# A change to a kernel

A Trainium2 kernel in raw Bass. Each change is traced through the code before it is run; then its result is given, and at the end why.

## The inputs

From the reference program:

~~~python
kernel_name = 'mk_macaron_d1_jaxref_r8_4761d8'
_drawn_inputs = setup_inputs
def setup_inputs(seed: int=0):
    np.random.seed(seed)
    _w = jnp.asarray
    def _L0_attn_setup():
        import jax, jax.numpy as jnp
        import numpy as np
        B, S, D = (2, 256, 256)
        H = 16
        HD = D // H
        key = jax.random.key(seed)
        ks = jax.random.split(key, 6)
        s = 1.0 / np.sqrt(D)
        return {'inputs': jax.random.normal(ks[0], (B, S, D), dtype=jnp.float32), 'w_q': jax.random.normal(ks[1], (D, D), dtype=jnp.float32) * s, 'w_k': jax.random.normal(ks[2], (D, D), dtype=jnp.float32) * s, 'w_v': jax.random.normal(ks[3], (D, D), dtype=jnp.float32) * s, 'w_o': jax.random.normal(ks[4], (D, D), dtype=jnp.float32) * s, 'b_o': jax.random.normal(ks[5], (D,), dtype=jnp.float32) * 0.02}
    _L0_attn_in = _L0_attn_setup()
    def _L0_ffn_setup():
        import jax, jax.numpy as jnp
        import numpy as np
        NUM_EXPERTS = 8
        TOP_K = 2
        key = jax.random.key(seed)
        ks = jax.random.split(key, 5)
        B, L, D, H = (2, 256, 256, 512)
        return {'layer_input': jax.random.normal(ks[0], (B, L, D), jnp.float32), 'router_weight': jax.random.normal(ks[1], (NUM_EXPERTS, D), jnp.float32) * 0.02, 'w_in': jax.random.normal(ks[2], (NUM_EXPERTS, 2 * H, D), jnp.float32) * 0.02, 'w_out': jax.random.normal(ks[3], (NUM_EXPERTS, D, H), jnp.float32) * 0.02, 'bias': jax.random.normal(ks[4], (D,), jnp.float32) * 0.02}
    _L0_ffn_in = _L0_ffn_setup()
    _d = {'L0_attn_inputs': _L0_attn_in['inputs'], 'L0_attn_w_q': _L0_attn_in['w_q'], 'L0_attn_w_k': _L0_attn_in['w_k'], 'L0_attn_w_v': _L0_attn_in['w_v'], 'L0_attn_w_o': _L0_attn_in['w_o'], 'L0_attn_b_o': _L0_attn_in['b_o'], 'L0_ffn_router_weight': _L0_ffn_in['router_weight'], 'L0_ffn_w_in': _L0_ffn_in['w_in'], 'L0_ffn_w_out': _L0_ffn_in['w_out'], 'L0_ffn_bias': _L0_ffn_in['bias']}
    _x0 = _d['L0_attn_inputs']
    _d['L0_attn_inputs'] = jax.random.normal(jax.random.fold_in(jax.random.key(seed), 1), (4, 256, 256), dtype=_x0.dtype)
    del _x0
    return _d
def setup_inputs(seed=0):
    import zlib
    import numpy as np
    out = dict(_drawn_inputs(seed))
    spreads = {}
    factors = {'L0_attn_b_o': 2.732,
     'L0_ffn_router_weight': 3.912,
     'L0_ffn_w_in': 3.387,
     'L0_ffn_w_out': 3.394}
    for name, (base, spread) in spreads.items():
        noise = np.random.default_rng([zlib.crc32(name.encode()), seed]).standard_normal(out[name].shape)
        drawn = base * np.exp(spread * noise) if base else spread * noise
        out[name] = jnp.asarray(drawn.astype(out[name].dtype))
    for name, factor in factors.items():
        out[name] = (out[name] * factor).astype(out[name].dtype)
    return out
~~~

## The kernel

This version passes the check below. Parts that the changes do not touch are left out, as marked.

~~~python
from contextlib import ExitStack
import numpy as np
import concourse.bass as bass
from concourse import mybir
ALU = mybir.AluOpType
ACT = mybir.ActivationFunctionType
F32 = mybir.dt.float32
F16 = mybir.dt.float16
BF16 = mybir.dt.bfloat16
I32 = mybir.dt.int32
U32 = mybir.dt.uint32
F32R = mybir.dt.float32r
AX_X = mybir.AxisListType.X
P = 128
BATCH, SEQ, D = 4, 256, 256
T = BATCH * SEQ
TILES = T // P
DK = D // P
E, TOPK, H = 8, 2, 512
HK = H // P
HEADS, HD = 16, 16
HPC = P // HD
HPAIRS = HEADS // 2
CPAIRS = HPC // 2
SLAG = 2
BLOCKS = (TOPK * T + E * (P - 1)) // P
EVEN, ODD = (BLOCKS + 1) // 2, BLOCKS // 2
LAST = 2
SCATTERED = BLOCKS - LAST
S_EVEN, S_ODD = (SCATTERED + 1) // 2, SCATTERED // 2
ACC_BANK = (5, 7, 3, 2)
PE_ROWS = (((1, 1), (2, 1), (3, 1), (3, 0)), ((1, 1), (2, 1), (3, 1)))
DVE_ROWS = tuple(tuple((i, k) for i in range(T // P // 2) for k in range(TOPK) if (i, k) not in rows) for rows in PE_ROWS)
PAIRS = TOPK * TILES
NEG = -1.0e30
AHEAD = 4
TURN_AFTER = 5
FULL = TOPK * T // P
PEELED = 3
LOOPED = (BLOCKS - 2 - PEELED) // 2
AFTER = PEELED + 2 * LOOPED
STAGES = 3
CONSTS = 20
IDENT_CONSTS = 3
KSLOTS = 2
P_SCALE = 2.0 ** 15
VBANK = (3, 4, 5, 6, 5, 6, 5, 6)
VALUES = {1: (0, 4), 3: (4, 6), 4: (6, 8)}
THIRDS = {3: (0, 4), 4: (4, 6), 5: (6, 8)}
VSLOTS = 4
LBANK = (3, 2)
CHUNK_STEP = (0, 3)
SUM_STEP, OUT_STEP = 5, 6
POOL_LEAD = 1
WARM_START, WARM_RANKS, WARM_PLAN, WARM_GATED = 12, (0, 6), (8, 6), (0, 0)
TPAIRS = TILES // 2
EPS = 1e-5
def build(nc, x_in, wq_in, wk_in, wv_in, wo_in, bo_in, wr_in, win_in, wout_in, bias_in, out):
    with ExitStack() as ctx:
        def sb(name, shape, dt=F32):
            return ctx.enter_context(nc.sbuf_tensor(name, shape, dt))
        def sem(name):
            return ctx.enter_context(nc.semaphore(name))
        bank = [ctx.enter_context(nc.psum_tensor(f"bank{i}", [P, 512], F32)) for i in range(8)]
        gate_dram = nc.dram_tensor("gate_scratch", (TOPK * T, 1), F32, kind="Internal").ap()
        xn_dram = nc.dram_tensor("xn_scratch", (T, D), F32, kind="Internal").ap()
        y_dram = nc.dram_tensor("y_scratch", (TOPK * T + BLOCKS * P, D), F32, kind="Internal").ap()
        w_hi = sb("w_hi", [P, E, DK, 2 * H], F32R)
        w_lo = sb("w_lo", [P, E, DK, 2 * H], F32R)
        with ExitStack() as room:
            slot_hot = [room.enter_context(nc.sbuf_tensor(f"slot_hot{k}", [P, TILES, P], F32R)) for k in range(LAST)]
        with ExitStack() as room:
            def room_sb(name, shape, dt=F32):
                return room.enter_context(nc.sbuf_tensor(name, shape, dt))
            wq, wk, wv, wo = [room_sb(name, [P, DK, D]) for name in ("wq", "wk", "wv", "wo")]
            v = room_sb("v", [P, TILES, HEADS, 3 * HD], BF16)
            v_rest = [room_sb(f"v_rest{u}", [P, HEADS, HD]) for u in range(VSLOTS)]
            with ExitStack() as inner_room:
                k_head = [inner_room.enter_context(nc.sbuf_tensor(f"k_head{u}", [P, 2, 2, SEQ], F32R)) for u in range(KSLOTS)]
            xnT_late = room_sb("xnT_late", [P, DK, T])
        w_out = sb("w_out", [P, E, HK, D])
        ctxT = wv
        xT_hi = [sb(f"xT_hi{u}", [P, DK, P], F32R) for u in range(2)]
        xT_lo = [sb(f"xT_lo{u}", [P, DK, P], F32R) for u in range(2)]
        q_hi, q_lo = xT_hi, xT_lo
        with ExitStack() as room:
            pT_hi = [room_sb(f"pT_hi{u}", [P, 3, P], F16) for u in range(4)]
            pT_lo = [room_sb(f"pT_lo{u}", [P, 3, P], F16) for u in range(4)]
            ctxv = room_sb("ctxv", [P, 2, HEADS, HD])
            room_sb("xnT_place", [P, DK, T])
            probs = [room_sb(f"probs{u}", [P, 2, 3, P]) for u in range(2)]
            k_hi = room_sb("k_hi", [P, DK, SEQ], F32R)
            k_lo = room_sb("k_lo", [P, DK, SEQ], F32R)
        with ExitStack() as room:
            room_sb("block_place", [P, 2 * 2 * D + 2 * H])
            gT_hi = room_sb("gT_hi", [P, HK, P], F32R)
            gT_lo = room_sb("gT_lo", [P, HK, P], F32R)
            wo_hi = [room_sb(f"wo_hi{u}", [P, HK, D], F32R) for u in range(2)]
            wo_lo = room_sb("wo_lo", [P, HK, D], F32R)
            gated_last = [room_sb(f"gated_last{part}", [P, D], F32R) for part in range(2)]
        with ExitStack() as room:
            gated_before = [room_sb("gated_before0", [P, D], F32R), room_sb("y_place", [P, D]),
# ... lines 103 to 140 left out
        before = sb("before", [P, P], F16)
        ones = sb("ones", [P, P], F16)
        col = sb("col", [P, P])
        block_edge = sb("block_edge", [P, E])
# ... lines 145 to 189 left out
        row_sum = placed[:, :, :, :].rearrange("p k i e -> p (k i e)")\
            .rearrange("p (b q h) -> p b q h", b=BATCH, q=2)
        inv_sum = sb("inv_sum", [P, 2, HEADS])
        x_loaded = [sem(f"x_loaded{i}") for i in range(TPAIRS)]
# ... lines 194 to 271 left out
        pv_done = sem("pv_done")
        inv_ready = sem("inv_ready")
        ctx_summed = sem("ctx_summed")
# ... lines 275 to 277 left out
        o_done = sem("o_done")
        attn_added = sem("attn_added")
        stats_done = sem("stats_done")
        block = ctx.enter_context(nc.Block())
        def after_first(f, j, n):
            return f or not isinstance(j, int) or j >= n
        def y_bank(j):
            return 1 if isinstance(j, int) and j == BLOCKS - 1 else 6
        def reach(eng, signal, count):
            if not isinstance(count, int) or count > 0:
                eng.wait_ge(signal, count)
        def sweep(eng, step):
            step(0, False, True)
            with eng.Fori(1, BATCH) as b:
                step(b, True, True)
            step(BATCH, True, False)
        def divide(eng, b):
            eng.wait_ge(inv_ready, b)
            eng.wait_ge(ctx_summed, b * 2)
            for qt in range(2):
                ins = eng.tensor_tensor(ctxv[:, qt, :, :], ctxv[:, qt, :, :],
                                        bc(inv_sum[:, qt, :], 2, [P, HEADS, HD]), ALU.mult)
            ins.then_inc(ctx_ready, 1)
        def bc(ap, axis, shape):
            return ap.unsqueeze(axis).to_broadcast(shape)
        x_rows = x_in.rearrange("b (j p) d -> p (b j) d", p=P)
# ... lines 304 to 313 left out
            def load_w_out(e):
                sp.dma_start(w_out[:, e, :, :], wout_in[e].rearrange("(k p) n -> p k n", p=P)).then_inc(wout_loaded[e], 16)
            def pass_on_w_out(f, experts=range(E)):
                for e in experts:
                    sp.wait_ge(wout_loaded[e], 16 * (f + 1))
                    sp.sem_inc(wout_ready)
            def split(e):
                sp.wait_ge(w_hi_ready, e + 1)
                sp.wait_ge(w_lo_front, e + 1)
                sp.wait_ge(w_lo_back, e + 1)
# ... lines 324 to 369 left out
        def _(pool):
            steps = [0]
            def then(ins):
                steps[0] += 1
                ins.then_inc(const_step, 1)
                pool.wait_ge(const_step, steps[0])
            def iota(t, pattern, base, mult):
                then(pool.iota(t, pattern, base=base, channel_multiplier=mult, allow_small_or_imprecise_dtypes=True))
            def select(t, pattern, base, mult, op, fill):
                then(pool.affine_select(out=t, in_=t, pattern=pattern, compare_op=op, fill=fill, base=base,
                                        channel_multiplier=mult))
            def inverse_root(phase, first=0, pairs=1):
                pool.wait_ge(var_ready, TPAIRS * phase + first + pairs)
                some = slice(2 * first, 2 * (first + pairs))
                pool.tensor_tensor(rstd[:, some], var_eps[:, some], minus_half[:, some], ALU.pow).then_inc(rstd_ready, pairs)
            then(pool.memset(ones[:, :], 1.0))
            then(pool.memset(ident[:, :], 0.0))
            select(ident[:, :], [[-1, P]], 0, 1, ALU.not_equal, 1.0)
# ... lines 388 to 410 left out
            def split_back(e):
                pool.wait_ge(w_hi_ready, e + 1)
                pool.tensor_tensor(w_lo[:, e, 1, :], stage[e % STAGES][:, 1, :], w_hi[:, e, 1, :].bitcast(F32),
                                   ALU.subtract).then_inc(w_lo_back, 1)
            def add_bias(phase, b):
                pool.wait_ge(xn_ready, TILES * (phase + 1))
                pool.tensor_tensor(x[:, :, :], x[:, :, :], bc(b[:, :], 1, [P, TILES, D]), ALU.add)\
                    .then_inc(bias_added, 1)
            def gather(f, j):
# ... lines 420 to 449 left out
            def ffn(f):
                if f == 0:
                    for e in range(TURN_AFTER):
                        split_back(e)
                pool.wait_ge(plan_ready, f + 1)
                pool.wait_ge(xn_stored, 16 * (f + 1))
                if f:
                    for i in range(TPAIRS):
                        pool.wait_ge(y_loaded[i], 16 * TOPK)
                for j in range(AHEAD):
                    if f == 0 and j == 2:
                        split_back(TURN_AFTER)
                    elif f == 0 and j == 3:
                        for e in range(TURN_AFTER + 1, E):
                            split_back(e)
                    gather(f, j)
                zero_rows(f)
                for j in range(SCATTERED):
                    if j + AHEAD < BLOCKS:
                        gather(f, j + AHEAD)
                    scatter(f, j)
                    if j == 6:
                        if f == 0:
                            pool.wait_ge(bias_loaded, 32)
                            then(pool.tensor_scalar(bias_half[:, :], bias_half[:, :], 0.5, None, ALU.mult))
                        add_bias(2 * f, bias_half)
                    elif j == SCATTERED // 2:
                        gather_gates(f)
                    elif j == SCATTERED // 2 + 2:
                        pool.wait_ge(gates_gathered, 16 * LAST * (f + 1))
                        pool.tensor_tensor(slot_gate[:, :], slot_gate[:, :], live[:, :], ALU.mult).then_inc(slot_gate_ready, 1)
                    half = j - (SCATTERED - 2 * LAST)
                    if half >= 0:
                        mark_tokens(f, half // 2, half % 2)
# ... lines 484 to 501 left out
            def step(b, old, new):
                for s in range(HPAIRS):
                    if old if s < SLAG else new:
                        mask_keys(b, s)
                    if old and new and s == SUM_STEP + POOL_LEAD:
                        divide(pool, b)
                    if s in THIRDS and not old:
                        for t in range(*THIRDS[s]):
                            pool.wait_ge(v_second_ready, t + 1)
                            pool.tensor_tensor(v[:, t, :, 2 * HD:3 * HD], v_rest[t % VSLOTS][:, :, :], v[:, t, :, HD:2 * HD],
                                               ALU.subtract).then_inc(v_ready, 1)
# ... lines 513 to 517 left out
        def _(act):
            def turn_out(phase, pairs=range(TPAIRS)):
                to = xnT_late if phase == 2 else xnT
                for pair in pairs:
                    act.wait_ge(xnT_in_psum, 4 * phase + pair + 1)
                    act.activation(to[:, :, pair * 256:(pair + 1) * 256],
                                   bank[pair % 2][:, :].rearrange("p (k t) -> p k t", k=DK), ACT.Copy)\
                        .then_inc(xnT_ready, 1)
            def scale_rows(f):
                for i, k in PE_ROWS[f]:
                    act.wait_ge(y_loaded[i], 16 * TOPK * (f + 1))
                    for t in (2 * i, 2 * i + 1):
                        ins = act.activation(y_in[:, t, k, :], y_in[:, t, k, :], ACT.Copy, scale=gate[:, k, t:t + 1])
                    ins.then_inc(y_scaled, 1)
            def split_front(e):
                act.wait_ge(stage_loaded[e % STAGES], 16 * (e // STAGES + 1))
                act.activation(w_hi[:, e, :, :], stage[e % STAGES][:, :, :], ACT.Copy).then_inc(w_hi_ready, 1)
# ... lines 535 to 558 left out
            def copy_y(f, j, u, scatters_before):
                act.wait_ge(y_done, f * BLOCKS + j + 1)
                if not isinstance(scatters_before, int) or scatters_before:
                    act.wait_ge(scattered[u], scatters_before * 16)
                if isinstance(j, int) and j == 1:
                    act.wait_ge(rows_zeroed, 16 * LAST * (f + 1))
                act.activation(y[u][:, :], bank[6][:, 0:D], ACT.Copy).then_inc(y_copied, 1)
            def gate_y(f, j):
                act.wait_ge(y_done, f * BLOCKS + j + 1)
                act.wait_ge(slot_gate_ready, f + 1)
                k = j - SCATTERED
                act.activation(gated_rows[k][0][:, :], bank[y_bank(j)][:, 0:D], ACT.Copy, scale=slot_gate[:, k:k + 1])\
                    .then_inc(gated_hi_ready, 1)
            def ffn(f):
                if f == 0:
                    turn_out(0, range(TPAIRS - 1))
                    split_front(0)
                act.wait_ge(xn_ready, TILES * (2 * f + 1))
                act.dma_start(xn_rows, (xn_late if f else xn)[:, :, :]).then_inc(xn_stored, 16)
                turn_out(2 * f, (TPAIRS - 1,))
                if f == 0:
                    for e in range(1, STAGES):
                        split_front(e)
                act.wait_ge(gap_ready, f + 1)
                act.activation(e1[:, :], gap[:, :], ACT.Exp).then_inc(e1_ready, 1)
                act.activation(unread[:, :], gap[:, :], ACT.Silu)
                base = (S_EVEN * f, S_ODD * f)
                if f == 0:
                    for e in range(STAGES, TURN_AFTER + 1):
                        split_front(e)
                copy_xT(f, 0, 0)
                if f == 0:
                    for e in range(TURN_AFTER + 1, E):
                        split_front(e)
                silu(f, 0, 0)
                copy_xT(f, 1, 1)
                act.wait_ge(plan_ready, f + 1)
                split_out(f, 0, 0)
                def body(j, u, of_parity, silu_next=True, copy_next=True):
                    if silu_next:
                        silu(f, j + 1, 1 - u)
                    copy_gT(f, j)
                    if silu_next:
                        split_out(f, j + 1, 1 - u)
                    if copy_next:
                        copy_xT(f, j + 2, u)
                    if isinstance(j, int) and j >= SCATTERED:
                        gate_y(f, j)
                    else:
                        copy_y(f, j, u, of_parity + base[u])
                for j in range(PEELED):
                    body(j, j % 2, j // 2)
                with act.Fori(0, LOOPED) as i:
                    for u in range(2):
                        body(i * 2 + (PEELED + u), (PEELED + u) % 2, i + (PEELED + u) // 2)
                for j in range(AFTER, BLOCKS):
                    body(j, j % 2, j // 2, j + 1 < BLOCKS, j + 2 < BLOCKS)
            ffn(0)
            scale_rows(0)
            act.activation(e1[:, :], gap[:, :], ACT.Exp)
            turn_out(1)
            act.wait_ge(x_added, TILES)
            def chunk(b, c):
                act.wait_ge(qk_done, b * DK + (c + 1))
                reach(act, head_scored, b * HPAIRS + (CPAIRS * (c + 1) - HPAIRS))
                act.activation(k_hi[:, c, :], bank[7][:, SEQ:2 * SEQ], ACT.Copy).then_inc(k_hi_ready, 1)
                act.activation(q_hi[c][:, :, :], bank[7][:, 0:SEQ].rearrange("p (q t) -> p q t", q=2), ACT.Copy,
                               scale=1.0 / SEQ ** 0.5).then_inc(qk_hi_ready, 1)
            def exps(b, s, tail):
                g = b * HPAIRS + (s - SLAG)
                p, u = (s - SLAG) % HPAIRS, s % 2
                batch = b if s >= SLAG else b - 1
                if tail:
                    act.wait_ge(tail_max_done, g + 1)
                    reach(act, probsT_done, g * 2 - 2)
                    for hh in range(2):
                        h = 2 * p + hh
                        act.activation(probs[u][:, hh, 1:3, :],
                                       bank[u][:, hh * SEQ:(hh + 1) * SEQ].rearrange("p (k t) -> p k t", k=2), ACT.Exp,
                                       bias=neg_max[u][:, 1, hh:hh + 1],
                                       accum_out=row_sum[:, bass.ds(batch, 1), 1, h:h + 1]).then_inc(tail_probs_ready, 1)
                    return
                act.wait_ge(head_max_done, g + 1)
                for hh in range(2):
                    h = 2 * p + hh
                    act.activation(probs[u][:, hh, 0, :], bank[2][:, P * hh:P * (hh + 1)], ACT.Exp,
                                   bias=neg_max[u][:, 0, hh:hh + 1],
                                   accum_out=row_sum[:, bass.ds(batch, 1), 0, h:h + 1]).then_inc(head_probs_ready, 1)
            def high(b, s):
                g = b * HPAIRS + (s - SLAG - 1)
                for hh in range(2):
                    act.wait_ge(probsT_done, g * 2 + (hh + 1))
                    reach(act, pv_done, g * 2 + (hh - 3))
                    act.activation(pT_hi[(s - 1) % 2 * 2 + hh][:, :, :],
                                   bank[3 + hh][:, 0:3 * P].rearrange("p (k t) -> p k t", k=3),
                                   ACT.Copy, scale=P_SCALE).then_inc(pT_hi_ready, 1)
            def step(b, old, new):
                for s in range(HPAIRS):
                    if not new and s == SUM_STEP:
                        turn_out(2, range(TPAIRS - 2))
                    if old and s == OUT_STEP:
                        act.wait_ge(ctxT_done, b)
                        act.activation(ctxT[:, :, :], bank[7][:, :].rearrange("p (k t) -> p k t", k=DK), ACT.Copy,
                                       scale=1.0 / P_SCALE).then_inc(ctxT_ready, 1)
                        if not new:
                            turn_out(2, (TPAIRS - 2,))
                    if old if s < SLAG else new:
                        exps(b, s, True)
                    if new and s in CHUNK_STEP:
                        chunk(b, CHUNK_STEP.index(s))
                    if old if s < SLAG else new:
                        exps(b, s, False)
                    if s in VALUES and not old:
                        first, last = VALUES[s]
                        for t in range(first, last + 1):
                            if t < last:
                                act.wait_ge(v_done, t + 1)
                                act.activation(v[:, t, :, 0:HD],
                                               bank[VBANK[t]][:, 0:D].rearrange("p (h d) -> p h d", h=HEADS),
                                               ACT.Copy).then_inc(v_first_ready, 1)
                            if t > first:
                                act.wait_ge(v_rest_ready, t)
                                act.activation(v[:, t - 1, :, HD:2 * HD], v_rest[(t - 1) % VSLOTS][:, :, :], ACT.Copy)\
                                    .then_inc(v_second_ready, 1)
                    if old if s < SLAG + 1 else new:
                        high(b, s)
            sweep(act, step)
            ffn(1)
            scale_rows(1)
        @block.vector
        def _(dve):
            steps = [0]
            def mark(ins):
                steps[0] += 1
                ins.then_inc(route_step, 1)
                return steps[0]
            def then(ins):
                dve.wait_ge(route_step, mark(ins))
            def measure(phase, i):
                two = slice(2 * i, 2 * i + 2)
                if phase == 0:
                    dve.wait_ge(x_loaded[i], 16)
                dve.bn_stats(stats[:, 2 * i, :], x[:, 2 * i, :])
                then(dve.bn_stats(stats[:, 2 * i + 1, :], x[:, 2 * i + 1, :]))
                dve.bn_aggr(mv[:, 2 * i, :], stats[:, 2 * i, :])
                then(dve.bn_aggr(mv[:, 2 * i + 1, :], stats[:, 2 * i + 1, :]))
                dve.tensor_scalar(var_eps[:, two], mv[:, two, 1], EPS, None, ALU.add).then_inc(var_ready, 1)
            def scale(phase, i):
                to = xn_late if phase == 2 else xn
                dve.wait_ge(rstd_ready, TPAIRS * phase + i + 1)
                for t in (2 * i, 2 * i + 1):
                    dve.tensor_scalar(to[:, t, :], x[:, t, :], mv[:, t, 0:1], rstd[:, t:t + 1], ALU.subtract, ALU.mult)\
                        .then_inc(xn_ready, 1)
            def normalise(phase):
                for i in range(TPAIRS + 1):
                    if i < TPAIRS:
                        measure(phase, i)
                    if i >= 1:
                        scale(phase, i - 1)
            def split_low(e):
                dve.wait_ge(w_hi_ready, e + 1)
                dve.tensor_tensor(w_lo[:, e, 0, :], stage[e % STAGES][:, 0, :], w_hi[:, e, 0, :].bitcast(F32),
                                  ALU.subtract).then_inc(w_lo_front, 1)
            def route(f):
# ... lines 723 to 747 left out
                dve.wait_ge(ranks_done, f + 1)
                placed_at = mark(dve.tensor_tensor(placed[:, :, :, :], choice[:, :, :, :], bc(ranks, 1, both), ALU.mult))
                over_at = mark(dve.tensor_tensor(over_edge[:, :, :], bc(bank[6][:, 0:E], 2, [P, E, E]),
                                                 bc(block_edge[:, :], 1, [P, E, E]), ALU.is_gt))
                dve.wait_ge(route_step, placed_at)
                rank_at = mark(dve.tensor_reduce(rank[:, :].rearrange("p (k i) -> p k i", k=TOPK), placed[:, :, :, :],
# ... lines 754 to 759 left out
                over_at = mark(dve.tensor_tensor(over_edge[:, :, :], expert_before[:, :, :],
                                                 bc(n_blocks[:, :], 1, [P, E, E]), ALU.mult))
                dve.wait_ge(route_step, rank_at)
                dve.tensor_scalar(blk_i[:, :], rank_i[:, :], P.bit_length() - 1, None, ALU.logical_shift_right)
# ... lines 764 to 766 left out
                def one_hot_rows(q):
                    shape = [P, q.stop - q.start, P]
                    return mark(dve.tensor_tensor(row_hot[:, q, :], bc(row_i[:, q], 2, shape), bc(col[:, :], 1, shape),
                                                  ALU.is_equal))
                dve.wait_ge(route_step, row_at)
# ... lines 772 to 786 left out
                dve.wait_ge(route_step, end_at)
                past_at = mark(dve.tensor_tensor(past[:, :, :], bc(end_block[:, :], 1, [P, BLOCKS, E]),
                                                 bc(block_no[:, :], 2, [P, BLOCKS, E]), ALU.is_le))
                dve.wait_ge(route_step, block_at)
                then(dve.tensor_tensor(blk_hot[:, :, :], bc(block_of[:, :], 2, [P, PAIRS, BLOCKS]),
                                       bc(block_no[:, :], 1, [P, PAIRS, BLOCKS]), ALU.is_equal))
                dve.tensor_tensor(blk_pair[:, :, :], blk_hot[:, :, :], bc(pair_id[:, :], 2, [P, PAIRS, BLOCKS]), ALU.mult)\
                    .then_inc(hot_ready, 1)
                dve.wait_ge(route_step, past_at)
# ... lines 796 to 815 left out
                each = [P, LAST, TILES]
                then(dve.tensor_tensor(slot_token[:, :, :], bc(gather_row[:, SCATTERED:BLOCKS], 2, each),
                                       bc(tile_edge[:, :], 1, each), ALU.subtract))
                dve.tensor_tensor(gate_row[:, :], gate_p[:, :], gate_q[:, :], ALU.bitwise_or).then_inc(slots_ready, 1)
            def copy_xT_low(f, j, u):
# ... lines 821 to 825 left out
            def expert(j):
                return dve.value_load(block_expert[0:1, bass.ds(j, 1)], min_val=0, max_val=E - 1)
# ... lines 828 to 833 left out
            def copy_gT_low(f, j):
                dve.wait_ge(gT_hi_ready, f * BLOCKS + j + 1)
                dve.tensor_tensor(gT_lo[:, :, :], bank[4][:, :].rearrange("p (c t) -> p c t", c=HK),
                                  gT_hi[:, :, :].bitcast(F32), ALU.subtract).then_inc(gT_lo_ready, 1)
# ... lines 838 to 864 left out
            def settle_all(f):
                settle(f, 0)
                for i in range(TPAIRS):
# ... lines 868 to 876 left out
                    if f == 0:
# ... lines 878 to 881 left out
                        if i >= 1:
                            scale(1, i - 1)
                        dve.wait_ge(route_step, measured)
                        dve.tensor_scalar(var_eps[:, two], mv[:, two, 1], EPS, None, ALU.add).then_inc(var_ready, 1)
                if f == 0:
                    scale(1, TPAIRS - 1)
            def ffn(f):
                route(f)
                if f == 0:
                    split_low(TURN_AFTER)
                copy_xT_low(f, 0, 0)
                if f == 0:
                    for e in range(TURN_AFTER + 1, E):
                        split_low(e)
                copy_xT_low(f, 1, 1)
                first = expert(0)
                gated(f, 0, 0)
                split_out_low(f, 0, 0, first)
                def body(j, u, gate_next=True, copy_next=True):
                    if gate_next:
                        e = expert(j + 1)
                    copy_gT_low(f, j)
                    if copy_next:
                        copy_xT_low(f, j + 2, u)
                    if gate_next:
                        gated(f, j + 1, 1 - u)
                        split_out_low(f, j + 1, 1 - u, e)
                for j in range(PEELED):
                    body(j, j % 2)
                with dve.Fori(0, LOOPED) as i:
                    for u in range(2):
                        body(i * 2 + (PEELED + u), (PEELED + u) % 2)
                for j in range(AFTER, BLOCKS):
                    body(j, j % 2, j + 1 < BLOCKS, j + 2 < BLOCKS)
                gate_y_low(f, SCATTERED)
                dve.wait_ge(bias_added, 2 * f + 1)
                add_rows(f, 0, 0)
                gate_y_low(f, SCATTERED + 1)
                add_rows(f, 0, 1)
                add_rows(f, 1, 0)
                settle_all(f)
# ... lines 923 to 925 left out
            def chunk(b, c):
                dve.wait_ge(qk_hi_ready, b * DK + (c + 1))
                dve.tensor_tensor(k_lo[:, c, :], bank[7][:, SEQ:2 * SEQ], k_hi[:, c, :].bitcast(F32), ALU.subtract)\
                    .then_inc(k_lo_ready, 1)
                dve.scalar_tensor_tensor(q_lo[c][:, :, :], bank[7][:, 0:SEQ].rearrange("p (q t) -> p q t", q=2),
                                         1.0 / SEQ ** 0.5, q_hi[c][:, :, :].bitcast(F32),
                                         ALU.mult, ALU.subtract).then_inc(qk_ready, 1)
            def maxima(b, s, tail):
                g = b * HPAIRS + (s - SLAG)
                u = s % 2
                if tail:
                    dve.wait_ge(tail_scored, g + 1)
                    reach(dve, tail_probs_ready, g * 2 - 2)
                    dve.tensor_reduce(neg_max[u][:, 1, :], bank[u][:, :].rearrange("p (h k) -> p h k", h=2),
                                      AX_X, ALU.max, negate=True).then_inc(tail_max_done, 1)
                else:
                    dve.wait_ge(head_scored, g + 1)
                    dve.tensor_reduce(neg_max[u][:, 0, :], bank[2][:, 0:2 * P].rearrange("p (h k) -> p h k", h=2),
                                      AX_X, ALU.max, negate=True).then_inc(head_max_done, 1)
            def low(b, s):
                g = b * HPAIRS + (s - SLAG - 2)
                for hh in range(2):
                    u = s % 2 * 2 + hh
                    dve.wait_ge(pT_hi_ready, g * 2 + (hh + 1))
                    dve.scalar_tensor_tensor(pT_lo[u][:, :, :], bank[3 + hh][:, 0:3 * P].rearrange("p (k t) -> p k t", k=3),
                                             P_SCALE, pT_hi[u][:, :, :], ALU.mult, ALU.subtract).then_inc(pT_lo_ready, 1)
            def add_up(b):
                sums = row_sum[:, bass.ds(b - 1, 1), :, :].rearrange("p o q h -> p (o q) h")
                dve.wait_ge(pv_done, b * HEADS)
                for qt in range(2):
                    dve.tensor_reduce(ctxv[:, qt, :, :], bank[5 + qt][:, :].rearrange("p (h w d) -> p h d w", w=2, d=HD),
                                      AX_X, ALU.add).then_inc(ctx_summed, 1)
                dve.reciprocal(inv_sum[:, :, :], sums).then_inc(inv_ready, 1)
            def add_attention(b):
                dve.wait_ge(o_done, b)
                rows = x[:, bass.ds(b * 2 - 2, 2), :]
                dve.tensor_tensor(rows, rows, bank[7][:, :].rearrange("p (q d) -> p q d", q=2), ALU.add)\
                    .then_inc(attn_added, 1)
            def measure_batch(b):
                dve.wait_ge(attn_added, b + 2)
                for t in (2 * b, 2 * b + 1):
                    ins = dve.bn_stats(stats[:, t, :], x[:, t, :])
                ins.then_inc(stats_done, 1)
            def sum_up(first, pairs):
                dve.wait_ge(stats_done, first + pairs)
                tiles = slice(2 * first, 2 * (first + pairs))
                for t in range(2 * first, 2 * (first + pairs)):
                    ins = dve.bn_aggr(mv[:, t, :], stats[:, t, :])
                then(ins)
                dve.tensor_scalar(var_eps[:, tiles], mv[:, tiles, 1], EPS, None, ALU.add).then_inc(var_ready, pairs)
            def step(b, old, new):
                for s in range(HPAIRS):
                    if old and s == SUM_STEP:
                        add_up(b)
                    if old if s < SLAG else new:
                        maxima(b, s, True)
                    if s in CHUNK_STEP and (old if s < SLAG + 2 else new):
                        low(b, s)
                    if old if s < SLAG else new:
                        maxima(b, s, False)
                    if new and s in CHUNK_STEP:
                        chunk(b, CHUNK_STEP.index(s))
                    if not new and s == 0:
                        measure_batch(0)
                    if not new and s == 1:
                        measure_batch(1)
                        measure_batch(2)
                        sum_up(0, TPAIRS - 1)
                    if not new and s == SUM_STEP:
                        divide(dve, b)
                        scale(2, 2)
                    if s not in CHUNK_STEP and (old if s < SLAG + 2 else new):
                        low(b, s)
                    if not new and s in (2, 3):
                        scale(2, s - 2)
                    if s in VALUES and not old:
                        for t in range(*VALUES[s]):
                            dve.wait_ge(v_first_ready, t + 1)
                            reach(dve, v_ready, t + 1 - VSLOTS)
                            dve.tensor_tensor(v_rest[t % VSLOTS][:, :, :],
                                              bank[VBANK[t]][:, 0:D].rearrange("p (h d) -> p h d", h=HEADS),
                                              v[:, t, :, 0:HD], ALU.subtract).then_inc(v_rest_ready, 1)
                    if s == OUT_STEP + 1:
                        if old:
                            add_attention(b)
                        else:
                            dve.sem_inc(attn_added, 1)
            sweep(dve, step)
            measure_batch(BATCH - 1)
            sum_up(TPAIRS - 1, 1)
            scale(2, TPAIRS - 1)
            ffn(1)
        @block.tensor
        def _(pe):
            def warm(n):
                for _ in range(n):
                    pe.matmul(bank[5][:, :], ones[:, :], bc(ones[:, :], 1, [P, 512 // P, P]), start=True, stop=True)
            def turn(phase, pairs=range(TPAIRS)):
                source = xn_late if phase == 2 else xn
                for pair in pairs:
                    pe.wait_ge(xn_ready, TILES * phase + 2 * pair + 2)
                    if pair >= 2:
                        pe.wait_ge(xnT_ready, 4 * phase + pair - 1)
                    for k in range(DK):
                        for i in range(2):
                            at = k * 256 + i * P
                            last = pe.transpose(bank[pair % 2][:, at:at + P], source[:, 2 * pair + i, k * P:(k + 1) * P],
                                                ident[:, :])
                    last.then_inc(xnT_in_psum, 1)
            def score_experts(f, pairs):
                source = xnT_late if f else xnT
                for pair in pairs:
                    pe.wait_ge(xnT_ready, 8 * f + pair + 1)
                    for i in (2 * pair, 2 * pair + 1):
                        for k in range(DK):
                            last = pe.matmul(bank[LBANK[pair == TPAIRS - 1]][:, i * E:(i + 1) * E], source[:, k, i * P:(i + 1) * P], wr[:, k, :],
                                             start=(k == 0), stop=(k == DK - 1))
                    if pair >= TPAIRS - 2:
                        last.then_inc(logits_done, 1)
            def route(f):
                pe.wait_ge(chosen_ready, f + 1)
                pe.wait_ge(const_step, CONSTS)
                flat = chosen[:, :, :].rearrange("p i e -> p (i e)")
                pe.matmul(bank[4][:, 0:TILES * E], before[:, :], flat, start=True, stop=False, skip_group_check=True)
                for i in range(TILES - 1):
                    left = TILES - 1 - i
                    pe.matmul(bank[4][:, (i + 1) * E:TILES * E].rearrange("p (i e) -> p i e", e=E), ones[:, :],
                              bc(chosen[:, i, :], 1, [P, left, E]), start=False, stop=(left == 1), skip_group_check=True)
                for i in range(TILES):
                    last = pe.matmul(bank[6][:, 0:E], ones[:, :], chosen[:, i, :], start=(i == 0), stop=(i == TILES - 1))
                last.then_inc(ranks_done, 1)
                warm(WARM_RANKS[f])
                pe.wait_ge(hot_ready, f + 1)
                for q in range(PAIRS):
                    last = pe.matmul(bank[7][:, 0:BLOCKS], row_hot[:, q, :], blk_pair[:, q, :], start=(q == 0),
                                     stop=(q == PAIRS - 1))
                last.then_inc(pairs_done, 1)
            def turn_block(f, j, u, gathers):
                pe.wait_ge(gathered[u], gathers * 16)
                if after_first(f, j, 1):
                    pe.wait_ge(xT_lo_ready, f * BLOCKS + j)
                for k in range(DK):
                    last = pe.transpose(bank[5][:, k * P:(k + 1) * P], xb[u][:, k * P:(k + 1) * P], ident[:, :])
                last.then_inc(xT_in_psum, 1)
            def expert(j):
                return pe.value_load(block_expert[0:1, bass.ds(j, 1)], min_val=0, max_val=E - 1)
# ... lines 1072 to 1096 left out
            def combine(f, j, u):
                pe.wait_ge(gT_hi_ready, f * BLOCKS + j + 1)
                if not isinstance(j, int) or 0 < j <= SCATTERED:
                    pe.wait_ge(y_copied, f * SCATTERED + j)
                for part, (tok, wts, ready) in enumerate(((gT_hi, wo_hi[u], wo_hi_ready), (gT_hi, wo_lo, wo_lo_ready),
# ... lines 1102 to 1107 left out
            def spread(f, j):
# ... lines 1109 to 1112 left out
                for i in range(TPAIRS):
                    for t in (2 * i, 2 * i + 1):
                        for part, rows in enumerate(gated_rows[k]):
                            last = pe.matmul(acc(t), slot_hot[k][:, t, :], rows[:, :], start=(k == 0 and part == 0 and t % 2 == 0),
                                             stop=(last_of[i] and part == 1 and t % 2 == 1), skip_group_check=True)
                    if last_of[i]:
                        last.then_inc(spread_done, 1)
            def acc(t):
                return bank[ACC_BANK[t // 2]][:, t % 2 * D:(t % 2 + 1) * D]
            def add_scaled(f):
                for n, (i, k) in enumerate(PE_ROWS[f]):
                    pe.wait_ge(y_scaled, f * len(PE_ROWS[0]) + n + 1)
                    last_of = all(pair != i for pair, _ in PE_ROWS[f][n + 1:])
                    for t in (2 * i, 2 * i + 1):
                        last = pe.matmul(acc(t), ident[:, :], y_in[:, t, k, :], start=False, stop=(last_of and t % 2 == 1),
                                         skip_group_check=True)
                    if last_of:
                        last.then_inc(spread_done, 1)
            def ffn(f):
                if f == 0:
                    for pair in range(TPAIRS):
                        turn(0, (pair,))
                        if pair == 0:
                            pe.wait_ge(router_loaded, 16)
                        else:
                            score_experts(0, (pair - 1,))
                else:
                    turn(2, (TPAIRS - 1,))
                score_experts(f, (TPAIRS - 1,))
                route(f)
                pe.wait_ge(plan_ready, f + 1)
                warm(WARM_PLAN[f])
                base = (EVEN * f, ODD * f)
                turn_block(f, 0, 0, base[0] + 1)
                first = expert(0)
                project(f, 0, 0, 0, first)
                project(f, 0, 0, 1, first)
                second = expert(1)
                turn_block(f, 1, 1, base[1] + 1)
                project(f, 1, 1, 0, second)
                warm(WARM_GATED[f])
                turn_gated(f, 0, 0)
                project(f, 1, 1, 1, second)
                def body(j, u, of_parity, gated_next=True, block_next=True):
                    if block_next:
                        e = expert(j + 2)
                        turn_block(f, j + 2, u, of_parity + (base[u] + 2))
                    combine(f, j, u)
                    if block_next:
                        project(f, j + 2, u, 0, e)
                    if gated_next:
                        turn_gated(f, j + 1, 1 - u)
                    if block_next:
                        project(f, j + 2, u, 1, e)
                for j in range(PEELED):
                    body(j, j % 2, j // 2)
                with pe.Fori(0, LOOPED) as i:
                    for u in range(2):
                        body(i * 2 + (PEELED + u), (PEELED + u) % 2, i + (PEELED + u) // 2)
                for j in range(AFTER, BLOCKS):
                    body(j, j % 2, j // 2, j + 1 < BLOCKS, j + 2 < BLOCKS)
                for j in range(SCATTERED, BLOCKS):
                    spread(f, j)
                add_scaled(f)
            pe.wait_ge(const_step, IDENT_CONSTS)
            warm(WARM_START)
            ffn(0)
            turn(1)
            pe.wait_ge(attn_w_loaded, 64)
            pe.wait_ge(xnT_ready, 8)
            def chunk(b, c):
                if c:
                    pe.wait_ge(qk_ready, b * DK + c)
                else:
                    reach(pe, attn_added, b)
                for w, to in ((wq, 0), (wk, SEQ)):
                    for k in range(DK):
                        last = pe.matmul(bank[7][:, to:to + SEQ], w[:, k, c * P:(c + 1) * P], xnT[:, k, bass.ds(b * SEQ, SEQ)],
                                         start=(k == 0), stop=(k == DK - 1))
                last.then_inc(qk_done, 1)
# ... lines 1193 to 1199 left out
            def scores(b, s, tail):
                g = b * HPAIRS + (s - SLAG)
                c, u = (s - SLAG) % HPAIRS // CPAIRS, s % 2
                keys = k_head[s % KSLOTS]
                mask = bc(neg_mask[:, :], 1, [P, 2, P])
                if tail:
                    if (s - SLAG) % CPAIRS == 0:
                        pe.wait_ge(qk_ready, b * DK + (c + 1 - (DK if s < SLAG else 0)))
                    pe.wait_ge(k_head_ready, g + 1)
                    reach(pe, tail_probs_ready, g * 2 - 2)
                    to = bank[u][:, :].rearrange("p (h k) -> p h k", h=2)
                else:
                    reach(pe, head_probs_ready, g * 2)
                    to = bank[2][:, 0:2 * P].rearrange("p (h k) -> p h k", h=2)
                width = SEQ if tail else P
                for n, (q, part) in enumerate(((q_hi[c], 0), (q_hi[c], 1), (q_lo[c], 0))):
                    pe.matmul(to, q[:, 1 if tail else 0, :], keys[:, part, :, 0:width], start=(n == 0), stop=False)
                pe.matmul(to[:, :, width - P:width], ident_b[:, :], mask, start=False, stop=True)\
                    .then_inc(tail_scored if tail else head_scored, 1)
            def turn_probs(b, s):
                g = b * HPAIRS + (s - SLAG - 2)
                for hh in range(2):
                    pe.wait_ge(head_probs_ready, g * 2 + (hh + 1))
                    reach(pe, pT_lo_ready, g * 2 + (hh - 1))
                    for i in range(3):
                        last = pe.transpose(bank[3 + hh][:, i * P:(i + 1) * P], probs[s % 2][:, hh, i, :], ident[:, :])
                    last.then_inc(probsT_done, 1)
            def weigh(b, s):
                g = b * HPAIRS + (s - SLAG - 3)
                ago = s < SLAG + 3
                for hh in range(2):
                    h = 2 * ((s - SLAG - 3) % HPAIRS) + hh
                    u = (s - 1) % 2 * 2 + hh
                    pe.wait_ge(pT_lo_ready, g * 2 + (hh + 1))
                    both, second = slice(2 * HD * h, 2 * HD * (h + 1)), slice(2 * HD * h + HD, 2 * HD * (h + 1))
                    for i, (qt, kt) in enumerate(((0, 0), (1, 0), (1, 1))):
                        rows = v[:, bass.ds(b * 2 + (kt - 2 * ago), 1), h, :]
                        to = bank[5 + qt]
                        pe.matmul(to[:, both], pT_hi[u][:, i, :], rows[:, :, 0:2 * HD], start=(kt == 0), stop=False)
                        pe.matmul(to[:, second], pT_hi[u][:, i, :], rows[:, :, 2 * HD:3 * HD], start=False, stop=False)
                        last = pe.matmul(to[:, both], pT_lo[u][:, i, :], rows[:, :, 0:2 * HD], start=False, stop=(kt == qt))
                    last.then_inc(pv_done, 1)
            def turn_context(b, new):
                pe.wait_ge(ctx_ready, b)
                if new:
                    pe.wait_ge(qk_ready, b * DK + DK)
                for c in range(DK):
                    for qt in range(2):
                        heads = ctxv[:, qt, c * HPC:(c + 1) * HPC, :].rearrange("p h d -> p (h d)")
                        last = pe.transpose(bank[7][:, c * SEQ + qt * P:c * SEQ + (qt + 1) * P], heads, ident[:, :])
                last.then_inc(ctxT_done, 1)
            def project_out(b):
                pe.wait_ge(ctxT_ready, b)
                for qt in range(2):
                    for c in range(DK):
                        last = pe.matmul(bank[7][:, qt * D:(qt + 1) * D], ctxT[:, c, qt * P:(qt + 1) * P], wo[:, c, :],
                                         start=(c == 0), stop=(c == DK - 1))
                last.then_inc(o_done, 1)
            def step(b, old, new):
                for s in range(HPAIRS):
                    if old and s == OUT_STEP + 1:
                        project_out(b)
                        if not new:
                            score_experts(1, range(TPAIRS - 1))
                    if old if s < SLAG else new:
                        scores(b, s, True)
                    if old if s < SLAG + 2 else new:
                        if not old and s == SLAG + 2:
                            pe.wait_ge(v_rest_ready, VALUES[1][1])
                        turn_probs(b, s)
                    if not new and s == SUM_STEP:
                        turn(2, range(TPAIRS - 2))
                    if old and s == OUT_STEP:
                        turn_context(b, new)
                        if not new:
                            turn(2, (TPAIRS - 2,))
                    if new and s in CHUNK_STEP:
                        chunk(b, CHUNK_STEP.index(s))
                    if old if s < SLAG else new:
                        scores(b, s, False)
                    if old if s < SLAG + 3 else new:
                        if s == SLAG + 3:
                            if old:
                                pe.wait_ge(ctx_summed, b * 2)
                            else:
                                pe.wait_ge(v_rest_ready, TILES)
                                pe.wait_ge(v_ready, 2)
                        weigh(b, s)
                    if s in VALUES and not old:
                        values(*VALUES[s])
                if not old:
                    pe.wait_ge(v_ready, TILES)
            sweep(pe, step)
            ffn(1)
def kernel(**inputs):
    import concourse.bacc as bacc
    from concourse.bass_utils import run_bass_kernel_spmd
    def lay(name, turned=False):
        a = np.asarray(inputs[name])
        return np.ascontiguousarray(np.swapaxes(a, -1, -2) if turned else a)
    arrays = {
        "x": lay("L0_attn_inputs"),
        "wq_t": lay("L0_attn_w_q", True),
        "wk_t": lay("L0_attn_w_k", True),
        "wv_t": lay("L0_attn_w_v", True),
        "wo_t": lay("L0_attn_w_o", True),
        "bo": lay("L0_attn_b_o"),
        "wr_t": lay("L0_ffn_router_weight", True),
        "win_t": lay("L0_ffn_w_in", True),
        "wout_t": lay("L0_ffn_w_out", True),
        "bias": lay("L0_ffn_bias"),
    }
    nc = bacc.Bacc("TRN2", target_bir_lowering=False, num_devices=1)
    ins = [nc.dram_tensor(f"in_{n}", a.shape, F32, kind="ExternalInput").ap() for n, a in arrays.items()]
    out = nc.dram_tensor("out", (BATCH, SEQ, D), F32, kind="ExternalOutput").ap()
    build(nc, *ins, out)
    return run_bass_kernel_spmd(nc, [{f"in_{n}": a for n, a in arrays.items()}], core_ids=[0]).results[0]["out"]
~~~

## The check

Each version is built for the chip and then run in the instruction-level simulator with its race detector on. The run must end, and the outputs must be finite and agree with the reference within bounds. A version can fail by a data race, a semaphore race, a deadlock, NaN or inf, wrong values, a read of memory that it has not written, or a refusal by the build. The simulator fills memory that was never written with NaN and refuses most reads of bytes that still belong to an earlier tile. The race detector takes semaphore waits and drains, with what follows from them, as order. Queue order serves between TensorE's matmuls and transposes, except in the row-tile case below; on another engine it does not order a compute instruction's write after an earlier compute instruction's read, whatever the distance. It also counts as data races, when nothing orders them, two engines on one PSUM bank and 32-partition quadrant, reads included; two matmuls from different row tiles of one tiling mode into one bank and quadrant; and two Pool instructions in which different Q7 cores both read or both write the same 16 partitions, the cores being counted from each operand's start partition. A wait on an engine's compute instruction covers its earlier compute instructions. Most reads of SBUF or PSUM bytes last written under another tensor's name are refused, padding included.

## Change 1, to the kernel above

~~~diff
--- before.py
+++ after.py
@@ -53,6 +53,7 @@
 SUM_STEP, OUT_STEP = 5, 6
 POOL_LEAD = 1
 WARM_START, WARM_RANKS, WARM_PLAN, WARM_GATED = 12, (0, 6), (8, 6), (0, 0)
+WARM_END = 2
 TPAIRS = TILES // 2
 EPS = 1e-5
 def build(nc, x_in, wq_in, wk_in, wv_in, wo_in, bo_in, wr_in, win_in, wout_in, bias_in, out):
@@ -655,13 +656,13 @@
             def step(b, old, new):
                 for s in range(HPAIRS):
                     if not new and s == SUM_STEP:
-                        turn_out(2, range(TPAIRS - 2))
+                        turn_out(2, range(1))
                     if old and s == OUT_STEP:
                         act.wait_ge(ctxT_done, b)
                         act.activation(ctxT[:, :, :], bank[7][:, :].rearrange("p (k t) -> p k t", k=DK), ACT.Copy,
                                        scale=1.0 / P_SCALE).then_inc(ctxT_ready, 1)
                         if not new:
-                            turn_out(2, (TPAIRS - 2,))
+                            turn_out(2, range(1, TPAIRS - 1))
                     if old if s < SLAG else new:
                         exps(b, s, True)
                     if new and s in CHUNK_STEP:
@@ -985,19 +986,18 @@
                         maxima(b, s, False)
                     if new and s in CHUNK_STEP:
                         chunk(b, CHUNK_STEP.index(s))
-                    if not new and s == 0:
-                        measure_batch(0)
-                    if not new and s == 1:
-                        measure_batch(1)
-                        measure_batch(2)
-                        sum_up(0, TPAIRS - 1)
                     if not new and s == SUM_STEP:
                         divide(dve, b)
+                        scale(2, 1)
                         scale(2, 2)
                     if s not in CHUNK_STEP and (old if s < SLAG + 2 else new):
                         low(b, s)
-                    if not new and s in (2, 3):
-                        scale(2, s - 2)
+                    if not new and s < BATCH - 1:
+                        measure_batch(s)
+                        if s == BATCH - 2:
+                            sum_up(0, BATCH - 1)
+                    if not new and s == SUM_STEP - 1:
+                        scale(2, 0)
                     if s in VALUES and not old:
                         for t in range(*VALUES[s]):
                             dve.wait_ge(v_first_ready, t + 1)
@@ -1017,9 +1017,9 @@
             ffn(1)
         @block.tensor
         def _(pe):
-            def warm(n):
+            def warm(n, into=5):
                 for _ in range(n):
-                    pe.matmul(bank[5][:, :], ones[:, :], bc(ones[:, :], 1, [P, 512 // P, P]), start=True, stop=True)
+                    pe.matmul(bank[into][:, :], ones[:, :], bc(ones[:, :], 1, [P, 512 // P, P]), start=True, stop=True)
             def turn(phase, pairs=range(TPAIRS)):
                 source = xn_late if phase == 2 else xn
                 for pair in pairs:
@@ -1261,18 +1261,23 @@
                         project_out(b)
                         if not new:
                             score_experts(1, range(TPAIRS - 1))
+                            warm(WARM_END)
                     if old if s < SLAG else new:
                         scores(b, s, True)
                     if old if s < SLAG + 2 else new:
                         if not old and s == SLAG + 2:
                             pe.wait_ge(v_rest_ready, VALUES[1][1])
                         turn_probs(b, s)
+                        if not new and s >= SLAG:
+                            pe.wait_ge(attn_added, BATCH)
+                            warm(WARM_END, 7)
                     if not new and s == SUM_STEP:
-                        turn(2, range(TPAIRS - 2))
+                        turn(2, range(1))
+                        warm(WARM_END, 7)
                     if old and s == OUT_STEP:
                         turn_context(b, new)
                         if not new:
-                            turn(2, (TPAIRS - 2,))
+                            turn(2, range(1, TPAIRS - 1))
                     if new and s in CHUNK_STEP:
                         chunk(b, CHUNK_STEP.index(s))
                     if old if s < SLAG else new:
~~~

### Trace

1. The hunks in order:
 - A new constant, `WARM_END = 2`.
 - ACT `step`, closing trip only: `turn_out(2, ...)` goes from pairs 0-1 at s=5 and pair 2 at s=6 to pair 0 at s=5 and pairs 1-2 at s=6. Touches banks 0/1, `xnT_late`, `xnT_in_psum`, `xnT_ready`.
 - DVE `step`, closing trip: `measure_batch` 0,1,2 go to s=0,1,2, after `low`. `sum_up(0,3)` goes to s=2, `scale(2,0)` to s=4, and `scale(2,1)` to s=5 after `divide`. Touches `stats`, `mv`, `var_eps`, `xn_late`, `stats_done`, `var_ready`, `xn_ready`, `route_step`.
 - PE `warm` gains a bank argument `into`.
 - PE `step`, closing trip: two dummy matmuls into bank 5 at s=7; `wait_ge(attn_added, 4)` and two into bank 7 at s=2 and s=3; two into bank 7 at s=5; `turn(2)` is regrouped as pair 0 at s=5 and pairs 1-2 at s=6.

2. When does the new code run? `sweep` calls `step(0, False, True)`, then loop trips b=1..3 with `True, True`, then `step(4, True, False)`. Every changed branch tests `not new`, or sits inside one that does. Hence b=4 only, s=0..7, and nothing inside the `Fori` changes.

3. Does `attn_added >= 4` arrive? The first trip's `dve.sem_inc(attn_added, 1)` gives 1. Trips 1, 2, 3 run `add_attention(b)` at s=7 and give 2, 3, 4. The closing trip gives 5. The value 4 therefore means that trip 3's read of bank 7 has finished. All increments come from DVE and nothing shown clears the semaphore.

4. Could that wait close a cycle? DVE reaches `add_attention(3)` at the end of trip 3. Before it, `low(3,7)` has g=27 and wants `pT_hi_ready` 56, which ACT gives in `high(3,6)` from `probsT_done` 56, made by PE `turn_probs(3,7)`. `maxima(3,7,·)` needs PE scores of trip 3. `o_done` 3 comes from `project_out(3)`, at the top of trip 3's s=7. All of these PE instructions precede trip 4's s=2. ACT's `high(3,7)` wants `turn_probs(4,0)`, also ahead of the new wait, and DVE does not need it before `add_attention(3)`. No cycle.

5. Is bank 7 free for `warm(WARM_END, 7)` at s=2, 3 and 5? Its users are `chunk`, `turn_context`, ACT's copies, `project_out` and `add_attention`. In the closing trip `chunk` needs `new` and does not run. The chunk(3,·) reads by ACT and DVE are behind trip 3's `pe.wait_ge(qk_ready, b * DK + DK)`, which wants 8. ACT's `ctxT` read of trip 3 is behind `ctxT_ready` 3 before `project_out(3)`. DVE's last read is `add_attention(3)`, covered by value 4. The next foreign reader is ACT after `ctxT_done` 4, which follows `turn_context(4)` at s=6. So no two engines meet on bank 7.

6. Do the dummy values leak into `turn_context`? Its four transposes fill columns 0..511 completely. In trips 2 and 3 transposes already land in bank 7 after `chunk` matmuls there had set bits, as the dummy matmuls do now. The bit state they meet is of the same kind. `project_out` then begins each half with `start=(c == 0)`. Closed.

7. Is bank 5 free at s=7? Banks 5/6 hold the `weigh` sums; the last `weigh` is at s=4. DVE `add_up(4)` waits `pv_done` 32, reads banks 5 and 6 and raises `ctx_summed` to 8. `divide(dve, 4)` waits `ctx_summed` 8, then raises `ctx_ready`. PE waits `ctx_ready` 4 in `turn_context` at s=6, one slot earlier than the warm. DVE's reads are complete by then. The warms at s=2..5 correctly avoid bank 5, where sums are still open. The `weigh` groups end with `stop=(kt == qt)`, so no open group is broken at s=7. While DVE reads bank 7 in `add_attention(4)`, PE is on bank 5, a different bank.

8. Operands: `ones` is fp16, written by Pool at the start, and `route(1)` still reads it under that name. The output is [P, 512] fp32, exactly one 2 KiB bank, and the moving operand is 4x128 = 512 columns. The Trainium skill's PSUM page limits one matmul output to one bank; this fits. All use the full 128 rows, so no two row tiles arise.

9. DVE statistics: `measure_batch(s)` waits `attn_added` s+2, that is 2, 3, 4, all reached in trip 3. Each gives `stats_done` one, and `sum_up(0, 3)` waits 3 at s=2. The `then(ins)` inside keeps `route_step` numbering, since no other mark lies between the old and the new place. `var_ready` still rises by 3 to 11. Tiles 0..5 here and 6..7 in the later `sum_up(3, 1)` are disjoint in `mv` and `var_eps`.

10. Can Pool stall? The call of `inverse_root` for phase 2 lies in lines left out. In the version before the change, `sum_up` followed `maxima(4,1,True)`, which needs `k_head_ready` 32. With 32 `mask_keys` calls in all (six in trip 0, eight in each loop trip, two at the end), the Pool call must already sit after the last `mask_keys`, or that version would lock. The new place adds a dependence on `low(4,2)`, whose producers are ACT and PE, with `turn_probs(4,2)` issued before the first warm. Pool's printed closing trip has nothing after s=1 that DVE wants earlier. Closed as far as the printed lines go.

11. `scale` to `turn`: after two phases `xn_ready` stands at 16. `scale(2,0)` at s=4 makes 18; pairs 1 and 2 at s=5 make 20 and 22. PE wants 18 at s=5, and 20 and 22 at s=6. DVE's s=5 needs `pv_done` 32 from PE's s=4, and `divide` comes before the scales, so `turn_context` is fed first. No loop of waits. The place of `xn_late` is left out, but each write to it now comes later or at the same slot, so earlier readers gain time and the consumers still wait on `xn_ready`.

12. `turn` against `turn_out`:

| pair | bank | PE waits | ACT waits | ACT makes `xnT_ready` |
|---|---|---|---|---|
| 0 | 0 | `xn_ready` 18 | `xnT_in_psum` 9 | 9 |
| 1 | 1 | 20 | 10 | 10 |
| 2 | 0 | 22, `xnT_ready` 9 | 11 | 11 |
| 3 | 1 | 24, `xnT_ready` 10 | 12 | 12 |

 At s=6 ACT copies `ctxT` before pairs 1-2, so `project_out` gets `ctxT_ready` 4. PE's wait for `xnT_ready` 9 is met by ACT's s=5. `score_experts(1, range(3))` wants 9, 10, 11 at s=7, after both sides issued them.

13. Old readers of banks 0/1: the last tail scores are at s=0 and s=1. `turn_probs(4,3)` has g=31 and waits `head_probs_ready` 64, an ACT increment after both tail `Exp`s. Those waited on DVE's maxima. Both reads are therefore behind PE before s=5.

14. Weighing: every changed wait has a reachable count and each moved write stays between its producer and its consumer. The riskiest new access is the bank 7 warm at s=2, closed by `pe.wait_ge(attn_added, BATCH)`. The bank 5 warm is closed by `pe.wait_ge(ctx_ready, b)`. What remains uncertain is Pool's unprinted `inverse_root` call and the placement of `xn_late`. The forecast is a pass.

Verdict before the run: it passes the check (chance of passing: 90 in 100).

### Result

The version passed the check.

## Why change 1 passed

A near version failed with a data race:

~~~text
PsumBankConflict: PSUM bank conflict (core 0): PE WRITE(bank5) and the earlier DVE READ(bank5) both use PSUM bank 5, partitions 0-31, and nothing orders them: the earlier instruction is DVE instruction #403 and engine PE is only synchronized with DVE instructions through #402.
Prior Instruction I-2767 : DVE TensorReduce wait:S[pv_done]>=64 out=[dt.float32@ctxv_set:[[512, 128], [1, 256]]] in=[dt.float32@bank5_set:[[512, 128], [32, 16], [1, 16], [16, 2]]] op=AluOpType.add axis=AxisListType.X  update:S[ctx_summed]++1
[cut]
~~~

From that version to this one:

~~~diff
--- before.py
+++ after.py
@@ -1018,7 +1018,7 @@
         @block.tensor
         def _(pe):
-            def warm(n):
+            def warm(n, into=5):
                 for _ in range(n):
-                    pe.matmul(bank[5][:, :], ones[:, :], bc(ones[:, :], 1, [P, 512 // P, P]), start=True, stop=True)
+                    pe.matmul(bank[into][:, :], ones[:, :], bc(ones[:, :], 1, [P, 512 // P, P]), start=True, stop=True)
             def turn(phase, pairs=range(TPAIRS)):
                 source = xn_late if phase == 2 else xn
@@ -1270,8 +1270,9 @@
                         turn_probs(b, s)
                         if not new and s >= SLAG:
-                            warm(WARM_END)
+                            pe.wait_ge(attn_added, BATCH)
+                            warm(WARM_END, 7)
                     if not new and s == SUM_STEP:
                         turn(2, range(1))
-                        warm(WARM_END)
+                        warm(WARM_END, 7)
                     if old and s == OUT_STEP:
                         turn_context(b, new)
~~~

The placement most likely to break is the warm-up at `s == SUM_STEP` of the closing trip. There DVE starts `add_up(4)`, whose two reductions read `bank[5]` and `bank[6]`. PE has only passed `turn(2, range(1))`, which waits `xn_ready` 18, a count that `scale(2, 0)` supplies one step earlier.

The near version called `warm(WARM_END)` there, which writes bank 5. The message shows the earlier DVE read waiting `pv_done` 64, which is 4 × 16, so it is `add_up(4)`. PE was synchronized only through the DVE instruction before it, likely the last of `scale(2, 0)`. The PE write is not named, but by elimination it is this warm-up: earlier bank 5 writes precede `pv_done` 64, and later ones follow `pe.wait_ge(ctx_ready, b)`.

The rule comes from the check and the message, and the PSUM page agrees: two engines may not use one bank and quadrant unordered.

`warm(WARM_END, 7)` moves the write away. Bank 7's last foreign read before that point is `add_attention(3)`, covered by `pe.wait_ge(attn_added, BATCH)`; ACT's next read waits `ctxT_done`. The bank 5 warm-up at s=7 stays safe behind `ctx_ready`. The near version's bank 5 warm-ups at s=2 and s=3 also write over sums that `add_up(4)` has not read yet; the message shown, which is cut, reports only the race.

On a chip. No chip run of this version is shown, and a pass in the simulator leaves that open.

The trace in hindsight. The forecast was right; steps 5 and 7 decided it.
- Steps 7 and 11 are false in "waits `pv_done` 32" and "DVE's s=5 needs `pv_done` 32": `b * HEADS` is 4 × 16 = 64, as the message prints.
- Step 7 is false for s=5 in "The warms at s=2..5 correctly avoid bank 5, where sums are still open": the last `weigh` is at s=4, so at s=5 the sums are closed on PE and the danger is DVE's unfinished `add_up(4)` read, which that sentence misses.

Step 9 is loose in "all reached in trip 3": trips 1, 2 and 3 reach 2, 3 and 4 in turn, as step 3 says.

Step 10 rested on Pool's left-out `inverse_root` call, and step 11 on the left-out place of `xn_late`; the pass settles both doubts for the simulator.

To carry over. When dummy matmuls are added between real ones, list for the chosen PSUM bank the last read by another engine before each insertion and find the PE wait that covers that read; a wait on an earlier instruction of the reading engine does not.
